# A change to a kernel

A Trainium2 kernel in raw Bass. Each change is traced through the code before it is run; then its result is given, and at the end why.

## The inputs

The reference program's inputs, by name, type and shape:

~~~text
x: float32 [8, 512, 256]
ctx_1024: float32 [8, 1024, 256]
mask_BxSxS2_bk1: bool [8, 512, 1024]
L0_xattn_Wq: float32 [256, 256]
L0_xattn_bq: float32 [256]
L0_xattn_Wk: float32 [256, 256]
L0_xattn_bk: float32 [256]
L0_xattn_Wv: float32 [256, 256]
L0_xattn_bv: float32 [256]
L0_xattn_Wo: float32 [256, 256]
L0_xattn_bo: float32 [256]
L0_ffn_Ws1: float32 [256, 1024]
L0_ffn_bs1: float32 [1024]
L0_ffn_Ws2: float32 [512, 256]
L0_ffn_bs2: float32 [256]
L0_ffn_We1: float32 [12, 256, 1536]
L0_ffn_be1: float32 [12, 1536]
L0_ffn_We2: float32 [12, 768, 256]
L0_ffn_be2: float32 [12, 256]
L0_ffn_Wr: float32 [256, 12]
L0_ffn_br: float32 [12]
~~~

## The kernel

This version passes the check below. Parts that the changes do not touch are left out, as marked.

~~~python
import concourse.bass as bass
from concourse import mybir
from contextlib import ExitStack
FP32, FP16, BF16 = mybir.dt.float32, mybir.dt.float16, mybir.dt.bfloat16
I32, U32, U8 = mybir.dt.int32, mybir.dt.uint32, mybir.dt.uint8
ALU, ACT, AX = mybir.AluOpType, mybir.ActivationFunctionType, mybir.AxisListType
P = 128
B, TQ, TK, D = 8, 512, 1024, 256
H, DH = 16, 16
QT = TQ // P
DT = D // P
N = B * TQ
# ... lines 13 to 17 left out
E, HS, HR = 12, 512, 768
# ... lines 19 to 23 left out
class Path:
    ONCE = ("cleared", "extras")
    ONLY_MASKED = ("mask_loaded", "mask_ready", "negm")
    def __init__(self, nc, ctx, name, chunks, buffers, masked, before=None):
# ... lines 28 to 30 left out
        self.per = dict(
            x_loaded=16, ctx_loaded=16 * c, res_loaded=16, mask_loaded=16, mask_ready=1,
            ln1_link=2, ve1=1, rstd1=1, xn_ready=1, xT_mm=2, xTh=2, xTl=2, q_mm=2, qf=2, qh=2, ql=2,
            cT_mm=c, cTh=c, cTl=c, k_mm=c, kf=c, kh=c, kl=c, v_mm=c, v_ready=c,
            qstk_w=32, qs_loaded=128, kstk_w=32 * c, kz_loaded=(96 if masked else 128) * c,
            s_mm=32 * c, max_done=32 * c, negm=1, mT_mm=1, mT_ready=1, m_saved=16, m_rows=32,
            st_mm=32 * c, exp_done=32 * c, pv_mm=8 * c, oT_ready=4, oX_mm=4, rec=4, on_ready=4,
            onT_mm=2, onTh=2, onTl=2, o_mm=2, res_ready=1, x1_done=2, ln2_link=2, ve2=1, rstd2=1,
            xn2_ready=1, xn2_saved=16, acc_done=1, x2T_mm=2, x2h=2, x2l=2, r_mm=1, rt_link=5,
            cleared=1, extras=16 * 2 * (buffers + max(buffers, c)))
        if before is None:
            self.passed = ctx.enter_context(nc.semaphore(f"{name}_passed"))
            self.sem = {n: ctx.enter_context(nc.semaphore(f"{name}_{n}")) for n in self.per}
            self.ahead = dict(self.per)
        else:
            self.passed, self.sem = before.passed, before.sem
            self.ahead = {n: before.ahead[n] + before.per[n] * (0 if n in self.ONLY_MASKED else 1 if n in self.ONCE else B)
                          for n in self.per}
    def start_ahead(self, eng):
        for n, s in self.sem.items():
            eng.sem_inc(s, self.ahead[n])
    def until(self, eng, name, count, alone=False):
        if isinstance(count, int) and count <= 0:
            return
        eng.wait_ge(self.sem[name], count + self.ahead[name])
        if alone and not isinstance(count, int):
# ... lines 57 to 64 stand in the diff
    sem, until, of, sem_per = path.sem, path.until, path.of, path.per
    def sb(name, shape, dt):
        return ctx.enter_context(nc.sbuf_tensor(f"{path.name}_{name}", shape, dt))
    xbuf = sb("xbuf", [P, QT, D], FP32)
    xres = sb("xres", [P, QT, D], FP32)
    xn = sb("xn", [P, QT, D], FP32)
    stats = sb("stats", [P, QT, 6], FP32)
    mv = sb("mv", [P, QT, 2], FP32)
    rstd = sb("rstd", [P, QT], FP32)
    xTh = sb("xTh", [P, DT, TQ], FP16)
# ... lines 75 to 87 left out
    V = [sb(f"V{u}", [P, 2, H, 32], FP32) for u in range(nk)]
# ... lines 89 to 106 left out
    x2l = sb("x2l", [P, DT, TQ], FP16)
# ... lines 108 to 110 left out
    topf = sb("topf", [P, QT, 2], FP32)
    if general:
        mask8 = sb("mask8", [P, QT, TK], U8)
        maskb = sb("maskb", [P, QT, TK], BF16)
    psS = [ctx.enter_context(nc.psum_tensor(f"{path.name}_psS{i}", [P, 512], FP32)) for i in range(2)]
    psT = [ctx.enter_context(nc.psum_tensor(f"{path.name}_psT{i}", [P, 512], FP32)) for i in range(2)]
    psV = [ctx.enter_context(nc.psum_tensor(f"{path.name}_psV{i}", [P, 512], FP32)) for i in range(2)]
    psM = [ctx.enter_context(nc.psum_tensor(f"{path.name}_psM{i}", [P, 512], FP32)) for i in range(2)]
    qstk, kstk = scratch["qstk"], scratch["kstk"]
    x_v = io["x"].rearrange("b (t p) d -> b p t d", p=P)
# ... lines 121 to 126 stand in the diff
        if general:
# ... lines 128 to 138 stand in the diff
    block = ctx.enter_context(nc.Block())
    @block.sync
    def _(sp):
        def until_sp(name, count):
            until(sp, name, count, alone=True)
        def load_x(b):
            until_sp("xn_ready", of("xn_ready", b, 0))
            sp.dma_start(xbuf[:], x_v[b]).then_inc(sem["x_loaded"], 16)
        def load_ctx(b, i):
            until_sp("cT_mm", of("cT_mm", b, i))
            sp.dma_start(cbuf[:], c_v[b, path.chunks[i]]).then_inc(sem["ctx_loaded"], 16)
        def load_res(b):
# ... lines 151 to 161 stand in the diff
                for s, part in enumerate((0, 1, 0)):
                    r = 64 * j + DH * s
                    src = qstk[part].rearrange("(t j r) q -> j r t q", j=2, r=DH)
# ... lines 165 to 176 stand in the diff
                for s, part in enumerate((0, 0, 1)):
                    r = 64 * j + DH * s
                    src = kstk[part].rearrange("(t j r) k -> j r t k", j=2, r=DH)
                    sp.dma_start(Kz[kv(u, i)][r:r + DH, :, j, :], src[j]).then_inc(sem["kz_loaded"], 16)
                if not general:
                    r = 64 * j + 49
                    row = scratch["kmask"][bass.ds(b, 1), path.chunks[i] * KC:(path.chunks[i] + 1) * KC]
                    sp.dma_start(Kz[kv(u, i)][r:r + MASK_ROWS, :, j, :],
                                 row.unsqueeze(1).to_broadcast([MASK_ROWS, NPAIR, KC])).then_inc(sem["kz_loaded"], 16)
        def extra_rows():
# ... lines 187 to 205 left out
        def save_xn2(b):
            until_sp("xn2_ready", of("xn2_ready", b, 1))
            sp.dma_start(keep["xn2"][:, bass.ds(b * QT, QT), :], xn2[:]).then_inc(sem["xn2_saved"], 16)
        extra_rows()
        if general:
            with sp.Fori(0, B) as b:
                until_sp("st_mm", of("st_mm", b, 0))
                sp.dma_start(mask8[:], m_v[b]).then_inc(sem["mask_loaded"], 16)
                load_x(b)
                for i in range(C):
# ... lines 216 to 222 stand in the diff
            until_sp("xn2_saved", of("xn2_saved", B, 0))
            return
# ... lines 225 to 245 stand in the diff
        held = [None, None]
        def misc(what, b, reader, k=1):
            bank = MISC[what]
            if held[bank]:
                until(pe, *held[bank])
            held[bank] = (reader, of(reader, b, k))
            return psM[bank]
        def transposes(what, b, src, done, reader):
            for dt in range(DT):
                ps = misc(f"{what}{dt}", b, reader, dt + 1)
                for t in range(QT):
                    mm = nc.tensor.transpose(ps[:, t * P:(t + 1) * P], src[:, t, dt * P:(dt + 1) * P], keep["ident"][:])
                mm.then_inc(sem[done], 1)
# ... lines 259 to 267 left out
        def xT(b):
            until(pe, "xn_ready", of("xn_ready", b, 1))
            transposes("xT", b, xn, "xT_mm", "xTl")
        def cT(b, i):
            until(pe, "ctx_loaded", of("ctx_loaded", b, 16 * (i + 1)))
            ps = misc("cT", b, "cTl", i + 1)
            for dt in range(DT):
                for t in range(2):
                    mm = nc.tensor.transpose(ps[:, dt * KC + t * P:dt * KC + (t + 1) * P],
                                             cbuf[:, t, dt * P:(dt + 1) * P], keep["ident"][:])
            mm.then_inc(sem["cT_mm"], 1)
        def q_proj(b):
            until(pe, "xTl", of("xTl", b, 2))
            for o in range(DT):
# ... lines 282 to 294 stand in the diff
                                   (lambda dt: cTh[:, dt, t * P:(t + 1) * P], lambda dt: cTl[:, dt, t * P:(t + 1) * P]),
                                   (w_cols("Wv", "h", 0, D), w_cols("Wv", "l", 0, D)), D)
            mm.then_inc(sem["v_mm"], 1)
        def scores(b, u, n):
            t, p, c = n // (NPAIR * C), n // C % NPAIR, n % C
            until(pe, "max_done", of("max_done", b, n - 1))
            out = psS[n % 2]
            mm = nc.tensor.matmul(out[:], Qs[u][:, p, t * P:(t + 1) * P], Kz[kv(u, c)][:, p, :, :],
                                  start=True, stop=not general)
            if general:
                for j in range(2):
                    mm = nc.tensor.matmul(out[:, j * KC:(j + 1) * KC], keep["negI"][:],
                                          maskb[:, t, c * KC:(c + 1) * KC], start=False, stop=(j == 1))
            mm.then_inc(sem["s_mm"], 1)
        def stacks_ready(b):
            until(pe, "qs_loaded", of("qs_loaded", b + 1, 0))
            until(pe, "kz_loaded", of("kz_loaded", b + 1, 0))
            if general:
                until(pe, "mask_ready", of("mask_ready", b, 1))
        def mT(b):
            if C == 1:
                until(pe, "max_done", of("max_done", b, 32))
            else:
                until(pe, "negm", of("negm", b, 1))
            ps = misc("mT", b, "mT_ready")
            for t in range(QT):
                mm = nc.tensor.transpose(ps[0:H, t * P:(t + 1) * P], negm[:, t, :], keep["ident"][:])
            mm.then_inc(sem["mT_mm"], 1)
# ... lines 323 to 336 left out
        def weighted(b, u, k):
            g, kb = k // (2 * C), k % (2 * C)
            until(pe, "exp_done", of("exp_done", b, 4 * k + 4))
            if k == 0:
                until(pe, "v_ready", of("v_ready", b, C))
            if kb == 0:
                until(pe, "oT_ready", of("oT_ready", b, g - 1))
            for i in range(4):
                mm = nc.tensor.matmul(psV[g % 2][32 * i:32 * i + 32, :], V[kv(u, kb // 2)][:, kb % 2, 4 * g + i, :],
# ... lines 346 to 348 left out
        def oX(b, g):
            until(pe, "oT_ready", of("oT_ready", b, g + 1))
            ps = misc(f"oX{g}", b, "on_ready", g + 1)
            for t in range(QT):
                mm = nc.tensor.transpose(ps[:, t * P:(t + 1) * P], oT[:, g % 2, t * P:(t + 1) * P], keep["ident"][:])
            mm.then_inc(sem["oX_mm"], 1)
        def onT(b):
            until(pe, "on_ready", of("on_ready", b, GROUPS))
            transposes("onT", b, on, "onT_mm", "onTl")
        def o_proj(b):
            until(pe, "onTl", of("onTl", b, 2))
            for k in range(2):
                ps = misc(f"O{k}", b, "x1_done", k + 1)
                for j in range(2):
                    lo = (2 * k + j) * P
                    mm = split_product(ps[:, j * D:(j + 1) * D],
                                       (lambda dt: onTh[:, dt, lo:lo + P], lambda dt: onTl[:, dt, lo:lo + P]),
                                       (w_cols("Wo", "h", 0, D), w_cols("Wo", "l", 0, D)), D)
                mm.then_inc(sem["o_mm"], 1)
        def x2T(b):
            until(pe, "xn2_ready", of("xn2_ready", b, 1))
            transposes("x2T", b, xn2, "x2T_mm", "x2l")
        def router(b):
            until(pe, "x2l", of("x2l", b, 2))
            ps = misc("R", b, "rt_link")
            for t in range(QT):
                mm = split_product(ps[:, t * E:(t + 1) * E],
                                   (lambda dt: x2h[:, dt, t * P:(t + 1) * P], lambda dt: x2l[:, dt, t * P:(t + 1) * P]),
# ... lines 377 to 383 stand in the diff
                held[:] = last_of(b - 1)
                xT(b)
                for i in range(C):
# ... lines 387 to 393 stand in the diff
                mT(b)
                for k in range(UNITS):
                    for i in range(4):
                        scores_T(b, 0, 4 * k + i)
                    weighted(b, 0, k)
                    if k % (2 * C) == 2 * C - 1:
                        oX(b, k // (2 * C))
                onT(b)
                o_proj(b)
                x2T(b)
                router(b)
            return
# ... lines 406 to 413 stand in the diff
        mT(0)
# ... lines 415 to 449 stand in the diff
            for dt in range(n):
                until(act, after, of(after, b, dt + 1))
                nc.scalar.activation(dst[:, dt, :], psM[MISC[f"{what}{dt}"]][:], ACT.Copy).then_inc(sem[done], 1)
        def xT_high(b):
            until(act, "q_mm", of("q_mm", b, 0))
            high("xT", xTh, b, "xT_mm", "xTh")
        def cT_high(b, i):
            until(act, "v_mm", of("v_mm", b, i))
            until(act, "cT_mm", of("cT_mm", b, i + 1))
            nc.scalar.activation(cTh[:].rearrange("p a k -> p (a k)"), psM[MISC["cT"]][:], ACT.Copy).then_inc(sem["cTh"], 1)
        def q_high(b):
            until(act, "qstk_w", of("qstk_w", b, 0))
            for o in range(DT):
                until(act, "qf", of("qf", b, o + 1))
                nc.scalar.activation(qh[:, o, :], qf[:, o, :], ACT.Copy).then_inc(sem["qh"], 1)
        def k_high(b, i):
            until(act, "kstk_w", of("kstk_w", b, 32 * i))
            until(act, "kf", of("kf", b, i + 1))
            nc.scalar.activation(kh[:].rearrange("p a k -> p (a k)"), kf[:].rearrange("p a k -> p (a k)"),
                                 ACT.Copy).then_inc(sem["kh"], 1)
        def max_T(b):
# ... lines 471 to 478 stand in the diff
                    until(act, "pv_mm", of("pv_mm", b, k + 1 - NPT // 4))
                nc.scalar.activation(PT[:, n % NPT, :], psT[n % 2][:], ACT.Exp).then_inc(sem["exp_done"], 1)
        def out_T(b, g):
            until(act, "oX_mm", of("oX_mm", b, g - 1))
            until(act, "pv_mm", of("pv_mm", b, 2 * C * (g + 1)))
            nc.scalar.activation(oT[:, g % 2, :], psV[g % 2][:], ACT.Copy).then_inc(sem["oT_ready"], 1)
        def onT_high(b):
            until(act, "o_mm", of("o_mm", b, 0))
            high("onT", onTh, b, "onT_mm", "onTh")
        def x2_high(b):
            until(act, "r_mm", of("r_mm", b, 0))
            high("x2T", x2h, b, "x2T_mm", "x2h")
        if general:
            with act.Fori(0, B) as b:
                xT_high(b)
                for i in range(C):
                    cT_high(b, i)
                    if i == 0:
                        q_high(b)
                    k_high(b, i)
                max_T(b)
                for k in range(UNITS):
                    exps(b, k)
                    if k % (2 * C) == 2 * C - 1:
                        out_T(b, k // (2 * C))
                onT_high(b)
                x2_high(b)
            return
# ... lines 507 to 532 stand in the diff
            for dt in range(DT):
                until(dve, after, of(after, b, dt + 1))
                nc.vector.tensor_tensor(dst[:, dt, :], psM[MISC[f"{what}{dt}"]][:], hi[:, dt, :],
                                        ALU.subtract).then_inc(sem[done], 1)
        def moments(b, src, st, mom, link):
            for t in range(QT):
                ins = nc.vector.bn_stats(st[:, t, :], src[:, t, :])
            ins.then_inc(sem[link], 1)
            until(dve, link, of(link, b, 1), alone=True)
            for t in range(QT):
# ... lines 543 to 549 left out
        def ln1_moments(b):
            until(dve, "x_loaded", of("x_loaded", b, 16), alone=True)
            moments(b, xbuf, stats, mv, "ln1_link")
        def ln1(b):
            until(dve, "rstd1", of("rstd1", b, 1))
            until(dve, "xT_mm", of("xT_mm", b, 0))
            normalise(xbuf, mv, rstd, xn).then_inc(sem["xn_ready"], 1)
        def xT_low(b):
            until(dve, "q_mm", of("q_mm", b, 0))
            low("xT", xTl, xTh, b, "xTh", "xTl")
        def cT_low(b, i):
            until(dve, "cTh", of("cTh", b, i + 1))
            nc.vector.tensor_tensor(cTl[:].rearrange("p a k -> p (a k)"), psM[MISC["cT"]][:],
                                    cTh[:].rearrange("p a k -> p (a k)"), ALU.subtract).then_inc(sem["cTl"], 1)
        def q_bias(b):
            for o in range(DT):
                until(dve, "ql", of("ql", b - 1, o + 1))
# ... lines 567 to 579 stand in the diff
                ins = nc.vector.tensor_tensor(V[kv(u, i)][:, t, :, 0:DH],
                                              psM[MISC["V"]][:, t * D:(t + 1) * D].rearrange("p (h r) -> p h r", h=H),
                                              keep["bv"][:].rearrange("p (h r) -> p h r", h=H), ALU.add)
            ins.then_inc(sem["v_ready"], 1)
        def maximum(b, n):
            t, p, c = n // (NPAIR * C), n // C % NPAIR, n % C
            until(dve, "s_mm", of("s_mm", b, n + 1))
            if n == 0:
                until(dve, "mT_mm", of("mT_mm", b, 0))
            src = psS[n % 2][:].rearrange("p (j k) -> p j k", j=2)
            if C == 1:
                nc.vector.tensor_reduce(negm[:, t, 2 * p:2 * p + 2], src, AX.X, ALU.max,
                                        negate=True).then_inc(sem["max_done"], 1)
            else:
                nc.vector.tensor_reduce(mx[:, t, 2 * p:2 * p + 2, c], src, AX.X, ALU.max).then_inc(sem["max_done"], 1)
        def row_max(b):
            if C > 1:
                until(dve, "max_done", of("max_done", b, 32 * C))
                nc.vector.tensor_reduce(negm[:].rearrange("p t h -> p (t h)"), mx[:].rearrange("p t h c -> p (t h) c"),
                                        AX.X, ALU.max, negate=True).then_inc(sem["negm"], 1)
        def normalised_out(b, g):
            k = MISC[f"oX{g}"]
            until(dve, "oX_mm", of("oX_mm", b, g + 1))
            src = psM[k][:].rearrange("p (t i r) -> p t i r", t=QT, i=4)
            until(dve, "on_ready", of("on_ready", b, g))
            nc.vector.reciprocal(rec[:], src[:, :, :, DH]).then_inc(sem["rec"], 1)
            until(dve, "rec", of("rec", b, g + 1))
            if g == 0:
                until(dve, "onT_mm", of("onT_mm", b, 0))
            dst = on.rearrange("p t (h r) -> p t h r", h=H)[:, :, 4 * g:4 * g + 4, :]
            nc.vector.tensor_tensor(dst, src[:, :, :, 0:DH], rec[:].unsqueeze(3).to_broadcast([P, QT, 4, DH]),
                                    ALU.mult).then_inc(sem["on_ready"], 1)
        def onT_low(b):
            until(dve, "o_mm", of("o_mm", b, 0))
            low("onT", onTl, onTh, b, "onTh", "onTl")
        def residual(b):
            until(dve, "res_ready", of("res_ready", b, 1))
            for k in range(2):
                until(dve, "o_mm", of("o_mm", b, k + 1))
                dst = xres[:, 2 * k:2 * k + 2, :].rearrange("p t d -> p (t d)")
                nc.vector.tensor_tensor(dst, psM[MISC[f"O{k}"]][:], dst, ALU.add).then_inc(sem["x1_done"], 1)
        def ln2_moments(b):
            until(dve, "x1_done", of("x1_done", b, 2), alone=True)
            moments(b, xres, stats2, mv2, "ln2_link")
        def ln2(b):
            until(dve, "rstd2", of("rstd2", b, 1))
            until(dve, "x2T_mm", of("x2T_mm", b, 0))
            until(dve, "xn2_saved", of("xn2_saved", b, 0))
            normalise(xres, mv2, rstd2, xn2).then_inc(sem["xn2_ready"], 1)
        def x2_low(b):
            until(dve, "r_mm", of("r_mm", b, 0))
            low("x2T", x2l, x2h, b, "x2h", "x2l")
        def route(b):
            until(dve, "r_mm", of("r_mm", b, 1))
            until(dve, "rt_link", of("rt_link", b, 0))
            nc.vector.tensor_tensor(lg[:], psM[MISC["R"]][:, 0:QT * E].rearrange("p (t e) -> p t e", t=QT),
                                    keep["br"][:].unsqueeze(1).to_broadcast([P, QT, E]), ALU.add).then_inc(sem["rt_link"], 1)
            until(dve, "rt_link", of("rt_link", b, 1), alone=True)
            for t in range(QT):
                ins = nc.vector.max(top[:, t, :], lg[:, t, :])
            ins.then_inc(sem["rt_link"], 1)
            until(dve, "rt_link", of("rt_link", b, 2), alone=True)
            for t in range(QT):
                ins = nc.vector.max_index(topi[:, t, :], top[:, t, :], lg[:, t, :])
            ins.then_inc(sem["rt_link"], 1)
            until(dve, "rt_link", of("rt_link", b, 3))
            nc.vector.tensor_copy(topf[:], topi[:, :, 0:2]).then_inc(sem["rt_link"], 1)
            nc.vector.tensor_tensor(keep["gap"][:, bass.ds(b * QT, QT)], top[:, :, 1], top[:, :, 0], ALU.subtract)
            until(dve, "rt_link", of("rt_link", b, 4))
# ... lines 649 to 652 left out
            ins.then_inc(sem["rt_link"], 1)
        if general:
            with dve.Fori(0, B) as b:
                until(dve, "mask_loaded", of("mask_loaded", b, 16))
                until(dve, "st_mm", of("st_mm", b, 0))
                nc.vector.tensor_copy(maskb[:], mask8[:]).then_inc(sem["mask_ready"], 1)
                ln1_moments(b)
                ln1(b)
                xT_low(b)
                for i in range(C):
# ... lines 663 to 669 stand in the diff
                for g in range(GROUPS):
                    normalised_out(b, g)
                onT_low(b)
                residual(b)
                ln2_moments(b)
                ln2(b)
                x2_low(b)
                route(b)
            return
        for b in range(2):
            ln1_moments(b)
# ... lines 681 to 720 stand in the diff
            until(pool, link, of(link, b, 2))
            until(pool, done, of(done, b, 0), alone=True)
            nc.gpsimd.tensor_scalar(rs[:], mom[:, :, 1], EPS, None, ALU.add).then_inc(sem[half], 1)
            until(pool, half, of(half, b, 1))
            nc.gpsimd.tensor_tensor(rs[:], rs[:], keep["minus_half"][:], ALU.pow).then_inc(sem[done], 1)
        def q_low(b):
            until(pool, "qstk_w", of("qstk_w", b, 0))
            for o in range(DT):
                until(pool, "qh", of("qh", b, o + 1))
                nc.gpsimd.tensor_tensor(ql[:, o, :], qf[:, o, :], qh[:, o, :], ALU.subtract).then_inc(sem["ql"], 1)
        def k_low(b, i):
            until(pool, "kstk_w", of("kstk_w", b, 32 * i))
            until(pool, "kh", of("kh", b, i + 1))
            nc.gpsimd.tensor_tensor(kl[:].rearrange("p a k -> p (a k)"), kf[:].rearrange("p a k -> p (a k)"),
                                    kh[:].rearrange("p a k -> p (a k)"), ALU.subtract).then_inc(sem["kl"], 1)
        def res_bias(b):
            until(pool, "res_loaded", of("res_loaded", b, 16))
            for t in range(QT):
                ins = nc.gpsimd.tensor_tensor(xres[:, t, :], xres[:, t, :], keep["bo"][:], ALU.add)
            ins.then_inc(sem["res_ready"], 1)
        def keep_x1(b):
            until(pool, "x1_done", of("x1_done", b, 2))
            for t in range(QT):
                ins = nc.gpsimd.tensor_tensor(keep["acc"][:, bass.ds(b * QT + t, 1), :].rearrange("p o d -> p (o d)"),
                                              xres[:, t, :], keep["bs2"][:], ALU.add)
            ins.then_inc(sem["acc_done"], 1)
        def rstd1(b):
            rstd_of(b, mv, "ln1_link", rstd, "rstd1", "ve1")
        def rstd2_(b):
            rstd_of(b, mv2, "ln2_link", rstd2, "rstd2", "ve2")
        for tile in Kz:
            nc.gpsimd.memset(tile[:], 0.0)
        for tile in V:
            nc.gpsimd.memset(tile[:, :, :, DH + 1:32], 0.0)
            ins = nc.gpsimd.memset(tile[:, :, :, DH:DH + 1], 1.0)
        ins.then_inc(sem["cleared"], 1)
        if general:
            with pool.Fori(0, B) as b:
                rstd1(b)
                q_low(b)
                for i in range(C):
                    k_low(b, i)
                res_bias(b)
                rstd2_(b)
                keep_x1(b)
# ... lines 766 to 783 stand in the diff
    inner = ExitStack()
    def sb(name, shape, dt):
        return inner.enter_context(nc.sbuf_tensor(f"setup_{name}", shape, dt))
    def sem(name):
        return ctx.enter_context(nc.semaphore(f"setup_{name}"))
    names = ["Wq", "Wk", "Wv", "Wo"]
    raw = [sb(f"raw{w}", [P, DT, D], FP32) for w in names]
    raw_r = sb("rawWr", [P, DT, E], FP32)
    raw_b = sb("raw_b", [4, P], FP32)
    mask_row = sb("mask_row", [B, TK], U8)
    kmask = sb("kmask", [B, TK], FP16)
    zeros = sb("zeros", [P, 4 * D], FP32)
    WORDS, LASTW = TK // 4, KC // 4
    mask8 = sb("mask8", [P, B, QT, WORDS], I32)
    sums = sb("sums", [P, B, WORDS], I32)
    first = sb("first", [P, B, LASTW], I32)
    first4 = sb("first4", [P, B, LASTW], I32)
    diff = sb("diff", [P, B, WORDS], I32)
# ... lines 802 to 813 left out
    def _(sp):
# ... lines 815 to 823 left out
        for b in range(B):
            sp.dma_start(first[:, b, :].bitcast(U8), io["mask"][b, 0, TK - KC:TK].partition_broadcast(P)).then_inc(mask_loaded, 16)
# ... lines 826 to 835 left out
        with sp.Fori(0, ROWS // (4 * P)) as i:
# ... lines 837 to 844 left out
    def _(pool):
# ... lines 846 to 862 left out
        pool.wait_ge(mask_loaded, 16 * (B + 1))
        for b in range(B):
# ... lines 865 to 897 left out
    def _(dve):
# ... lines 899 to 911 left out
        dve.wait_ge(mask_loaded, 16 * (B + 1))
        then(nc.vector.tensor_scalar(first4[:], first[:], 2, None, ALU.logical_shift_left))
        dve.wait_ge(summed, (QT - 1) * B)
# ... lines 915 to 946 left out
def scratch_tensors(nc):
    def dram(name, shape, dt):
        return nc.dram_tensor(name, shape, dt).ap()
    return dict(qstk=dram("qstk", [2, D, TQ], FP16), kstk=dram("kstk", [2, D, KC], FP16),
                xs=dram("expert_in", [ROWS, D], FP32), ys=dram("expert_out", [ROWS, D], FP32),
                max_rows=dram("max_rows", [H, TQ], FP16), kmask=dram("kmask_rows", [B, TK], FP16), q_rows=dram("q_rows", [DH, TQ], FP16),
# ... lines 953 to 955 left out
NBLK = (2 * N + E * (NB - 1)) // NB
# ... lines 957 to 959 left out
class Stage:
    def __init__(self, nc, ctx, name, pairs):
        self.pairs = pairs
        self.per = dict(x_loaded=16, xT_mm=1, xh=1, xl=1, h_mm=pairs, gelu=pairs, act=pairs, acth=pairs,
                        actl=pairs, y_mm=1, y_ready=1, y_stored=16)
        self.ahead = dict(self.per)
        self.passed = ctx.enter_context(nc.semaphore(f"{name}_passed"))
        self.sem = {n: ctx.enter_context(nc.semaphore(f"{name}_{n}")) for n in self.per}
    start_ahead, until, of = Path.start_ahead, Path.until, Path.of
def feed_forward(nc, io, keep, scratch, shared, expert):
# ... lines 970 to 982 left out
    first = sb("first", [P, E], FP32)
# ... lines 984 to 1030 left out
    def of(stage, name, m, k=0):
        return stage.of(name, m, k)
    def table(eng, which, e, most):
        return eng.value_load(which[0:1, bass.ds(e, 1)], min_val=0, max_val=most)
    def experts(eng, before, body):
        eng.wait_ge(table_ready, 1)
        with eng.Fori(0, E // 2) as half:
            for u in range(2):
                e = half * 2 + u
                n = table(eng, blocks_i, e, N // NB)
                at = table(eng, first_i, e, NBLK - 1)
                if before:
                    before(e, u)
                def own(t):
                    with eng.If(t < n):
                        body(u, nc.s_assert_within(at + t, 0, NBLK - 1, skip_runtime_bounds_check_because=
                                                   "t < n, and an expert's last block is within all experts' blocks"))
                with eng.Fori(0, FEW) as t:
                    own(t)
                with eng.If(n > FEW):
                    with eng.Fori(FEW, N // NB) as t:
                        own(t)
    def shared_blocks(eng, body):
        with eng.Fori(0, N // NB - 1) as m:
            body(m, True)
        body(N // NB - 1, False)
    block = ctx.enter_context(nc.Block())
    @block.sync
    def _(sp):
# ... lines 1060 to 1064 left out
        def until(stage, name, count):
            stage.until(sp, name, count, alone=True)
# ... lines 1067 to 1070 left out
        with sp.Fori(0, N // NB - 1) as m:
# ... lines 1072 to 1091 left out
    def _(pool):
        def wait_alone(sem, count):
            pool.wait_ge(sem, count)
            if not isinstance(count, int):
# ... lines 1096 to 1151 left out
        def used(e):
            done = table(pool, first_i, e - 1, NBLK)
            expert.until(pool, "y_ready", done, alone=True)
        with pool.Fori(1, E // 2 - 1) as half:
# ... lines 1156 to 1171 left out
    def _(pe):
# ... lines 1173 to 1188 left out
        def ffn(stage, m, wa, wb, more):
# ... lines 1190 to 1201 left out
            if more:
# ... lines 1203 to 1214 left out
        shared_blocks(pe, lambda m, more: ffn(shared, m, s1, s2, more))
# ... lines 1216 to 1221 left out
    def _(act):
# ... lines 1223 to 1231 left out
        def ffn(stage, m, bias, more):
# ... lines 1233 to 1246 left out
            if more:
                row_high(stage, m + 1)
        row_high(shared, 0)
        shared_blocks(act, lambda m, more: ffn(shared, m, bs1T, more))
# ... lines 1251 to 1256 left out
    def _(dve):
# ... lines 1258 to 1275 left out
        then(nc.vector.tensor_tensor(first[:], cum[:], blocks[:], ALU.subtract))
        nc.vector.tensor_copy(first_i[:, 0:E], first[:])
        then(nc.vector.tensor_copy(first_i[:, E:E + 1], cum[:, E - 1:E]))
        dve.sem_inc(table_ready, 1)
        then(nc.vector.tensor_scalar(first[:], first[:], float(NB), None, ALU.mult))
        then(nc.vector.tensor_tensor(place[:], psR[:, 0:NT * E].rearrange("p (t e) -> p t e", e=E),
                                     run[at][:, PAD - 1:PAD - 1 + NT, :], ALU.add))
        then(nc.vector.tensor_tensor(place[:], place[:], first[:].unsqueeze(1).to_broadcast([P, NT, E]), ALU.add))
# ... lines 1284 to 1295 left out
        def ffn(stage, m, bias, more, result):
# ... lines 1297 to 1311 left out
            if more:
# ... lines 1313 to 1321 left out
        shared_blocks(dve, lambda m, more: ffn(shared, m, bs1T, more, add_shared))
# ... lines 1323 to 1356 left out
_INS = dict(x="x", ctx="ctx_1024", mask="mask_BxSxS2_bk1", Wq="L0_xattn_Wq", bq="L0_xattn_bq", Wk="L0_xattn_Wk",
# ... lines 1358 to 1360 left out
def kernel(**inputs):
# ... lines 1362 to 1371 left out
    io["out"] = nc.dram_tensor("out_0_dram", (B, TQ, D), FP32, kind="ExternalOutput").ap()
# ... lines 1373 to 1375 left out
~~~

## The check

Each version is built for the chip and then run in the instruction-level simulator with its race detector on. The run must end, and the outputs must be finite and agree with the reference within bounds. A version can fail by a data race, a semaphore race, a deadlock, NaN or inf, wrong values, a read of memory that it has not written, or a refusal by the build. The simulator fills memory that was never written with NaN and refuses most reads of bytes that still belong to an earlier tile.

## Change 1, to the kernel above

~~~diff
--- before.py
+++ after.py
@@ -57,8 +57,8 @@
             eng.sem_inc(self.passed, 1)
     def of(self, name, b, k):
         return b * self.per[name] + k
-MISC = dict(oX0=0, oX1=1, oX2=0, mT=1, oX3=0, xT0=1, xT1=0, onT0=1, onT1=0, cT=1, O0=0, O1=1,
-            Q0=0, Q1=1, K=0, V=1, x2T0=0, x2T1=1, R=0)
+MISC = dict(oX3=1, cT=0, xT0=1, xT1=0, onT0=1, onT1=0, oX0=1, K=0, O0=1, O1=0, Q0=1, Q1=0,
+            mT=1, oX1=0, x2T0=1, x2T1=0, oX2=1, V=0, R=1)
 def attention(nc, path, io, keep, scratch):
     ctx = ExitStack()
     C, NB, general = path.nc_, path.buffers, path.masked
@@ -121,6 +121,7 @@
     c_v = io["ctx"].rearrange("b (c t p) d -> b c p t d", p=P, t=2)
     m_v = io["mask"].rearrange("b (t p) k -> b p t k", p=P)
     UNITS = 2 * C * GROUPS
+    SCORES = (0, 0, 7, 7, 6, 6, 6, 0)
     def kv(u, c):
         return c if general else u
     def batches(eng, body):
@@ -128,11 +129,14 @@
             with eng.Fori(0, B) as b:
                 body(b, 0)
             return
-        with eng.Fori(0, B // 2 - 1) as pair:
-            body(pair * 2, 0)
+        body(0, 0)
+        with eng.Fori(0, (B - 4) // 2) as pair:
             body(pair * 2 + 1, 1)
-        body(B - 2, 0)
-        body(B - 1, 1)
+            body(pair * 2 + 2, 0)
+        for b in range(B - 3, B):
+            body(b, b % 2)
+    def first(b):
+        return isinstance(b, int) and b == 0
     def follows(b, n):
         return not isinstance(b, int) or b + n < B
     nc.disable_value_cache = general
@@ -151,11 +155,12 @@
             until_sp("acc_done", of("acc_done", b, 0))
             until_sp("xn2_ready", of("xn2_ready", b, 0))
             sp.dma_start(xres[:], x_v[b]).then_inc(sem["res_loaded"], 16)
-        def stack_q(b, u):
+        def write_q(b):
             until_sp("qs_loaded", of("qs_loaded", b, 0))
             for part, (tile, done) in enumerate(((qh, "qh"), (ql, "ql"))):
                 until_sp(done, of(done, b, DT))
                 sp.dma_start(qstk[part].rearrange("(o p) q -> p o q", p=P), tile[:]).then_inc(sem["qstk_w"], 16)
+        def stack_q(b, u):
             until_sp("qstk_w", of("qstk_w", b, 32))
             until_sp("st_mm", of("st_mm", b - NB + 1, 0))
             for j in range(2):
@@ -165,12 +170,13 @@
                     sp.dma_start(Qs[u][r:r + DH, :, :], src[j]).then_inc(sem["qs_loaded"], 16)
                 r = 64 * j + 48
                 sp.dma_start(Qs[u][r:r + 1, :, :], scratch["zero_row"][:, 0:NPAIR, :]).then_inc(sem["qs_loaded"], 16)
-        def stack_k(b, u, i):
+        def write_k(b, i):
             n = sem_per["kz_loaded"] // C
             until_sp("kz_loaded", of("kz_loaded", b, n * i))
             for part, (tile, done) in enumerate(((kh, "kh"), (kl, "kl"))):
                 until_sp(done, of(done, b, i + 1))
                 sp.dma_start(kstk[part].rearrange("(o p) k -> p o k", p=P), tile[:]).then_inc(sem["kstk_w"], 16)
+        def stack_k(b, u, i):
             until_sp("kstk_w", of("kstk_w", b, 32 * (i + 1)))
             until_sp("st_mm", of("st_mm", b - NB + 1, 0))
             for j in range(2):
@@ -216,7 +222,9 @@
                     load_ctx(b, i)
                     if i == 0:
                         load_res(b)
+                        write_q(b)
                         stack_q(b, 0)
+                    write_k(b, i)
                     stack_k(b, 0, i)
                 max_rows(b, 0)
                 save_xn2(b)
@@ -225,21 +233,31 @@
         for b in range(2):
             load_x(b)
             load_ctx(b, 0)
-            stack_q(b, b)
-            stack_k(b, b, 0)
+            write_q(b)
+            write_k(b, 0)
+            if b == 0:
+                stack_q(b, b)
+                stack_k(b, b, 0)
+        load_x(2)
+        load_ctx(2, 0)
         max_rows(0, 0)
         def slot(b, u):
+            if follows(b, 1):
+                stack_q(b + 1, 1 - u)
+                stack_k(b + 1, 1 - u, 0)
+            if follows(b, 3):
+                load_x(b + 3)
+                load_ctx(b + 3, 0)
             if follows(b, 2):
-                load_x(b + 2)
-                load_ctx(b + 2, 0)
+                write_k(b + 2, 0)
+                write_q(b + 2)
+            if not first(b):
+                save_xn2(b - 1)
             load_res(b)
             if follows(b, 1):
                 max_rows(b + 1, 1 - u)
-            if follows(b, 2):
-                stack_q(b + 2, u)
-                stack_k(b + 2, u, 0)
-            save_xn2(b)
         batches(sp, slot)
+        save_xn2(B - 1)
         until_sp("xn2_saved", of("xn2_saved", B, 0))
     @block.tensor
     def _(pe):
@@ -282,13 +300,14 @@
                 ps = misc(f"Q{o}", b, "qf", o + 1)
                 split_product(ps[:], (w_cols("Wq", "h", o * P, P), w_cols("Wq", "l", o * P, P)),
                               (lambda dt: xTh[:, dt, :], lambda dt: xTl[:, dt, :]), TQ).then_inc(sem["q_mm"], 1)
-        def kv_proj(b, i):
+        def k_proj(b, i):
             until(pe, "cTl", of("cTl", b, i + 1))
             ps = misc("K", b, "kf", i + 1)
             for o in range(DT):
                 mm = split_product(ps[:, o * KC:(o + 1) * KC], (w_cols("Wk", "h", o * P, P), w_cols("Wk", "l", o * P, P)),
                                    (lambda dt: cTh[:, dt, :], lambda dt: cTl[:, dt, :]), KC)
             mm.then_inc(sem["k_mm"], 1)
+        def v_proj(b, i):
             ps = misc("V", b, "v_ready", i + 1)
             for t in range(2):
                 mm = split_product(ps[:, t * D:(t + 1) * D],
@@ -377,7 +396,7 @@
                                    (w_cols("Wr", "h", 0, E), w_cols("Wr", "l", 0, E)), E)
             mm.then_inc(sem["r_mm"], 1)
         def last_of(b):
-            return [("rt_link", of("rt_link", b, 1)), ("x2l", of("x2l", b, 2))]
+            return [("x2l", of("x2l", b, 2)), ("rt_link", of("rt_link", b, 1))]
         until(pe, "extras", sem_per["extras"])
         if general:
             with pe.Fori(0, B) as b:
@@ -387,7 +406,8 @@
                     cT(b, i)
                     if i == 0:
                         q_proj(b)
-                    kv_proj(b, i)
+                    k_proj(b, i)
+                    v_proj(b, i)
                 stacks_ready(b)
                 for n in range(32 * C):
                     scores(b, 0, n)
@@ -406,8 +426,9 @@
         for b in range(2):
             xT(b)
             cT(b, 0)
+            k_proj(b, 0)
             q_proj(b)
-            kv_proj(b, 0)
+            v_proj(b, 0)
         stacks_ready(0)
         for n in range(32):
             scores(0, 0, n)
@@ -415,35 +436,56 @@
         for bank in held:
             until(pe, *bank)
         def slot(b, u):
-            held[:] = last_of(b - 1)
+            if not isinstance(b, int) or b == B - 3:
+                held[:] = [("v_ready", of("v_ready", b + 1, 1)), ("on_ready", of("on_ready", b - 1, 3))]
+            done = 0
             for i in range(4):
                 scores_T(b, u, i)
-            if follows(b, 1):
-                stacks_ready(b + 1)
             for k in range(UNITS):
-                for i in range(4):
-                    if k + 1 < UNITS:
+                if k == 2 and follows(b, 1):
+                    stacks_ready(b + 1)
+                more = SCORES[k] if follows(b, 1) else 0
+                for i in range(max(4, more)):
+                    if i < 4 and k + 1 < UNITS:
                         scores_T(b, u, 4 * (k + 1) + i)
-                    if follows(b, 1):
-                        scores(b + 1, 1 - u, 4 * k + i)
+                    if i < more:
+                        scores(b + 1, 1 - u, done + i)
+                done += more
                 weighted(b, u, k)
-                if k in (3, 5, 7):
-                    oX(b, (k - 3) // 2)
-            if follows(b, 1):
-                mT(b + 1)
-            oX(b, 3)
+                if k == 0 and not first(b):
+                    until(pe, "rt_link", of("rt_link", b - 2, 1))
+                    oX(b - 1, 3)
+                if k == 0 and follows(b, 2):
+                    cT(b + 2, 0)
+                if k == 1 and follows(b, 2):
+                    xT(b + 2)
+                if k == 2 and not first(b):
+                    onT(b - 1)
+                if k == 3:
+                    oX(b, 0)
+                if k == 3 and follows(b, 2):
+                    k_proj(b + 2, 0)
+                if k == 4 and not first(b):
+                    o_proj(b - 1)
+                if k == 5 and follows(b, 2):
+                    q_proj(b + 2)
+                if k == 6 and follows(b, 1):
+                    mT(b + 1)
+                if k == 6:
+                    oX(b, 1)
+                if k == 6 and not first(b):
+                    x2T(b - 1)
+            oX(b, 2)
             if follows(b, 2):
-                xT(b + 2)
-            onT(b)
-            if follows(b, 2):
-                cT(b + 2, 0)
-            o_proj(b)
-            if follows(b, 2):
-                q_proj(b + 2)
-                kv_proj(b + 2, 0)
-            x2T(b)
-            router(b)
+                v_proj(b + 2, 0)
+            if not first(b):
+                router(b - 1)
         batches(pe, slot)
+        oX(B - 1, 3)
+        onT(B - 1)
+        o_proj(B - 1)
+        x2T(B - 1)
+        router(B - 1)
     @block.scalar
     def _(act):
         def high(what, dst, b, after, done, n=DT):
@@ -471,8 +513,8 @@
             until(act, "m_rows", of("m_rows", b, 0))
             until(act, "mT_mm", of("mT_mm", b, 1))
             nc.scalar.activation(mT16[:], psM[MISC["mT"]][0:H, :], ACT.Copy).then_inc(sem["mT_ready"], 1)
-        def exps(b, k):
-            for i in range(4):
+        def exps(b, k, these=range(4)):
+            for i in these:
                 n = 4 * k + i
                 until(act, "st_mm", of("st_mm", b, n + 1))
                 if i == 0:
@@ -507,26 +549,33 @@
         for b in range(2):
             xT_high(b)
             cT_high(b, 0)
+            k_high(b, 0)
             q_high(b)
-            k_high(b, 0)
         max_T(0)
         def slot(b, u):
             for k in range(UNITS):
-                exps(b, k)
+                exps(b, k, (0, 1))
+                if k == 1 and follows(b, 2):
+                    cT_high(b + 2, 0)
+                if k == 2 and follows(b, 2):
+                    xT_high(b + 2)
+                if k == 3 and not first(b):
+                    onT_high(b - 1)
+                if k == 7 and follows(b, 1):
+                    max_T(b + 1)
+                if k == 7 and not first(b):
+                    x2_high(b - 1)
+                exps(b, k, (2, 3))
                 if k in (2, 4, 6):
                     out_T(b, (k - 2) // 2)
+                if k == 4 and follows(b, 2):
+                    k_high(b + 2, 0)
+                if k == 6 and follows(b, 2):
+                    q_high(b + 2)
             out_T(b, 3)
-            if follows(b, 1):
-                max_T(b + 1)
-            if follows(b, 2):
-                xT_high(b + 2)
-            onT_high(b)
-            if follows(b, 2):
-                cT_high(b + 2, 0)
-                q_high(b + 2)
-                k_high(b + 2, 0)
-            x2_high(b)
         batches(act, slot)
+        onT_high(B - 1)
+        x2_high(B - 1)
     @block.vector
     def _(dve):
         def low(what, dst, hi, b, after, done):
@@ -567,13 +616,14 @@
                 until(dve, "q_mm", of("q_mm", b, o + 1))
                 nc.vector.tensor_scalar(qf[:, o, :], psM[MISC[f"Q{o}"]][:], keep["bqk"][:, o:o + 1], DH ** -0.5,
                                         ALU.add, ALU.mult).then_inc(sem["qf"], 1)
-        def k_bias(b, u, i):
+        def k_bias(b, i):
             until(dve, "kl", of("kl", b, i))
             until(dve, "k_mm", of("k_mm", b, i + 1))
             for o in range(DT):
                 ins = nc.vector.tensor_scalar(kf[:, o, :], psM[MISC["K"]][:, o * KC:(o + 1) * KC],
                                               keep["bqk"][:, 2 + o:3 + o], None, ALU.add)
             ins.then_inc(sem["kf"], 1)
+        def v_bias(b, u, i):
             until(dve, "pv_mm", of("pv_mm", b - NB + 1, 0))
             until(dve, "v_mm", of("v_mm", b, i + 1))
             for t in range(2):
@@ -663,7 +713,8 @@
                     cT_low(b, i)
                     if i == 0:
                         q_bias(b)
-                    k_bias(b, 0, i)
+                    k_bias(b, i)
+                    v_bias(b, 0, i)
                 for n in range(32 * C):
                     maximum(b, n)
                 row_max(b)
@@ -681,40 +732,62 @@
             ln1(b)
             xT_low(b)
             cT_low(b, 0)
+            k_bias(b, 0)
             q_bias(b)
-            k_bias(b, b, 0)
+            v_bias(b, b, 0)
         for n in range(32):
             maximum(0, n)
-        row_max(0)
         def slot(b, u):
+            done = 0
+            if follows(b, 2):
+                ln1_moments(b + 2)
+                ln1(b + 2)
             for k in range(UNITS):
-                if follows(b, 1):
-                    for i in range(4):
-                        maximum(b + 1, 4 * k + i)
-                if k in (3, 5, 7):
-                    normalised_out(b, (k - 3) // 2)
-                if k == 4 and follows(b, 2):
-                    ln1_moments(b + 2)
-                if k == 6 and follows(b, 2):
-                    ln1(b + 2)
-            if follows(b, 1):
-                row_max(b + 1)
-            normalised_out(b, 3)
+                more = SCORES[k] if follows(b, 1) else 0
+                for i in range(more):
+                    if i == 2:
+                        between(b, k)
+                    maximum(b + 1, done + i)
+                if more <= 2:
+                    between(b, k)
+                done += more
+            if not first(b):
+                x2_low(b - 1)
+            normalised_out(b, 2)
             if follows(b, 2):
-                xT_low(b + 2)
-            onT_low(b)
+                v_bias(b + 2, u, 0)
+            if not first(b):
+                route(b - 1)
+        def between(b, k):
+            if not first(b):
+                if k == 1:
+                    normalised_out(b - 1, 3)
+                if k == 3:
+                    onT_low(b - 1)
+                if k == 5:
+                    residual(b - 1)
+                    ln2_moments(b - 1)
+                if k == 6:
+                    ln2(b - 1)
+            if k in (4, 7):
+                normalised_out(b, (k - 4) // 3)
             if follows(b, 2):
-                cT_low(b + 2, 0)
-            residual(b)
-            ln2_moments(b)
-            if follows(b, 2):
-                q_bias(b + 2)
-            ln2(b)
-            if follows(b, 2):
-                k_bias(b + 2, u, 0)
-            x2_low(b)
-            route(b)
+                if k == 1:
+                    cT_low(b + 2, 0)
+                if k == 2:
+                    xT_low(b + 2)
+                if k == 4:
+                    k_bias(b + 2, 0)
+                if k == 6:
+                    q_bias(b + 2)
         batches(dve, slot)
+        normalised_out(B - 1, 3)
+        onT_low(B - 1)
+        residual(B - 1)
+        ln2_moments(B - 1)
+        ln2(B - 1)
+        x2_low(B - 1)
+        route(B - 1)
     @block.gpsimd
     def _(pool):
         def rstd_of(b, mom, link, rs, done, half):
@@ -766,18 +839,25 @@
             return
         for b in range(2):
             rstd1(b)
+            k_low(b, 0)
             q_low(b)
-            k_low(b, 0)
         def slot(b, u):
             if follows(b, 2):
                 rstd1(b + 2)
-            res_bias(b)
-            rstd2_(b)
+            if not first(b):
+                res_bias(b - 1)
+            if follows(b, 2):
+                k_low(b + 2, 0)
+            if not first(b):
+                rstd2_(b - 1)
             if follows(b, 2):
                 q_low(b + 2)
-                k_low(b + 2, 0)
-            keep_x1(b)
+            if not first(b):
+                keep_x1(b - 1)
         batches(pool, slot)
+        res_bias(B - 1)
+        rstd2_(B - 1)
+        keep_x1(B - 1)
     nc.disable_value_cache = False
     ctx.close()
 def setup(nc, ctx, io, keep, scratch, path_list):
~~~

### Trace

1. The hunks in order, with B=8, C=1 and NB=2 on the unmasked path.
 - `MISC`: new map of psM banks 0/1.
 - `SCORES` sums to 7+7+6+6+6=32; new `first(b)`; `batches` is now 0, then the loop, then B-3..B-1.
 - SP: `write_q`/`write_k` split from `stack_q`/`stack_k`; loads three ahead, stacks one ahead, `save_xn2` one late.
 - PE: `k_proj`/`v_proj` split; `last_of` swapped; slot mixes b-1, b, b+1, b+2; new `held` seed.
 - ACT: `exps` in halves with work between; DVE: `k_bias`/`v_bias` split, `between`, `row_max` calls gone; Pool reordered, tails after every loop.

2. Does every batch occur once, in bounds? `(B - 4) // 2` is 2, so pairs 0,1 give b=1,2,3,4 with u=1,0,1,0; then 5,6,7 with u=1,0,1. In the loop `follows(b, 3)` is always true, and its last index is 4+3=7. At b=5, `follows(5,3)` is false. `first` is false for loop values, whose least is 1, so b-1≥0. `keep["xn2"]`, `acc` and `gap` slices therefore stay in range.

3. Is a count negative? `rt_link` of(b-2,1) at b=1 is -5+1=-4, plus ahead 5 gives 1, met from the start. That is right, since no router has run.

4. psM order in PE slot b. Bank 1: oX3(b-1), xT0, onT0, oX0, O0, Q0, mT, x2T0, oX2, R. Bank 0: cT, xT1, onT1, K, O1, Q1, oX1, x2T1, V. Is the reset right? At entry bank 0 was last V(b+1), and the seed names `v_ready` of(b+1,1). Bank 1 was last R(b-2), yet the seed names `on_ready` of(b-1,3). The gap is closed by `until(pe, "rt_link", of("rt_link", b - 2, 1))` directly before `oX(b - 1, 3)`, bank 1's first use. Slot 0 ends with router skipped and oX2(0), V(2) held: the same seed at b=1. Slots 6 and 7 keep the Python tracking. The tail's oX3(7) waits for held rt_link(6,1).

5. Masked path: x2T1 is bank 0 and R bank 1, matching the swapped `last_of`. K and V now share bank 0, so `v_proj` waits for `kf`; `k_mm` is already incremented and DVE runs `k_bias` before `v_bias`. oX2 and oX3 share bank 1; oX3 waits for `on_ready` of(b,3), which needs only oX2. Both close.

6. Can ACT's insertions deadlock PE? By the unchanged two-bank psT scheme, scores_T(4k+4) needs about 4k+3 exps; that wait is in omitted lines. Work between exps (k,1) and (k,2) must then need PE only through iteration k-1. k=1 cT_high: cT at k=0. k=2 xT_high: xT at 1. k=3 onT_high: onT at 2. k=7 max_T and x2_high: mT, x2T at 6. All hold. `out_T` after k=2,4,6 needs weighted 1,3,5 and `oX_mm` of(b,-1), of(b,0), of(b,1): oX2(b-1), oX3(b-1) at k=0, oX0(b) at k=3. They hold.

7. k_high after exps(4) needs `kf`, from `between(b,4)`, reached after 14+2=16 maxima. PE iteration 4 issues scores 14 and 15 at i=0,1, after scores_T 20 and 21, which need only exps through (4,3). Closed. q_high after exps(6) needs maxima 26+2=28: scores 26, 27 likewise at i=0,1. Before `q_bias`, `ln2(b-1)` needs Pool's rstd2; Pool is past k_low, whose `kh` came at k=4. q_low comes later in Pool, so no cycle.

8. PE's own bank waits against DVE. k=1 xT0/xT1 need normalised_out(b-1,3)/cT_low in between(1). k=2 needs xT_low. k=3 needs onT_low after nine maxima, scores 7,8 issued. k=4 O0/O1 need normalised_out(b,0)/k_bias. k=5 needs residual(b-1), with xres loaded in SP slot b-1. k=6 x2T0 needs mT_ready from ACT k=7, whose first exps use scores_T 28,29 already issued; x2T1 needs on_ready of(b,2) from between(7), and oX1 precedes it. End: oX2 and V need x2_low; R needs normalised_out(b,2). None waits for later PE work.

9. SP slot b: does `stack_q(b+1)` overwrite live data? It waits `st_mm` of(b,0), so b-1's reads of Qs[1-u] and Kz[1-u] are done. PE's `stacks_ready(b+1)` at k=2 precedes the first nonzero SCORES entry. `write_k(b+2)` waits `kz_loaded` of(b+2,0), so kstk has been read; write_q likewise. In the prologue write_q(1) follows stack_q(0), and stack_q(1) comes in slot 0. The DMA increments stay separate because SP waits `qstk_w` of(b,32) between batches; waiting for the full count is what the Trainium skill's DMA page requires.

10. SP's tail in slot b: save_xn2(b-1) waits for ln2(b-1) in DVE slot b. load_res(b) waits `acc_done` of(b,0), meaning keep_x1(b-1) in Pool slot b, after q_low(b+2), whose `qh` arrives after ACT k=6. max_rows(b+1) follows and PE needs its rows only in slot b+1. Slot 1: keep_x1(0) needs residual(0), whose load_res(0) was slot 0. No cycle. Inside `max_rows` is left out.

11. Single buffers with longer lives. cTh/cTl(b+2) live until v_proj; cT_high(b+3) waits `v_mm` of(b+3,0), and cT_low waits behind cTh. xbuf: load_x(b+3) waits for xn_ready of b+2. V[u]: v_bias(b+2) waits `pv_mm` of(b+1,0), all of b. xn2: ln2(b-1) waits for the save of b-2. oT[1]: out_T(b,1) waits for oX3(b-1). `on`: normalised_out(b,0) waits for onT(b-1). xres: load_res(b) waits for both readers of b-1. kf and qf wait for kl and ql.

12. Does removing `row_max(0)` lose negm? For C=1 its body is empty and `maximum` writes negm; mT waits `max_done` 32. Masked retains it. `between` is defined before `batches(dve, slot)` calls slot. No SBUF tensor is added and operands keep their engines.

13. Forecast: no cycle, unordered reuse or wrong index appears. The riskiest access is oX3(b-1) writing bank 1 after R(b-2) under a seed that omits it; the explicit `rt_link` wait closes it. Remaining doubt lies in omitted waits in `max_rows` and `scores_T`. A pass is expected.

Verdict before the run: it passes the check (chance of passing: 85 in 100).

### Result

The version passed the check.

## Why change 1 passed

A near version failed with a data race:

~~~text
PsumBankConflict: PSUM bank conflict (core 0): PE WRITE(fast_psM1) and the earlier DVE READ(fast_psM1) both use PSUM bank 7, partitions 0-31, and nothing orders them: the earlier instruction is DVE instruction #143 and engine PE is only synchronized with DVE instructions through #141.
Prior Instruction I-4275 : DVE TensorTensor wait:S[fast_rec]>=7 out=[dt.float32@fast_on_set+128:[[1024, 128], [256, 4], [1, 64]]] in=[dt.float32@fast_psM1_set:[[512, 128], [32, 16], [1, 16]], dt.float32@fast_rec_set:[[16, 128], [1, 16], [0, 16]]] op=AluOpType.mult  update:S[fast_on_ready]++1
[cut]
~~~

From that version to this one:

~~~diff
--- before.py
+++ after.py
@@ -438,5 +438,5 @@
         def slot(b, u):
             if not isinstance(b, int) or b == B - 3:
-                held[:] = [("v_ready", of("v_ready", b + 1, 1)), ("rt_link", of("rt_link", b - 2, 1))]
+                held[:] = [("v_ready", of("v_ready", b + 1, 1)), ("on_ready", of("on_ready", b - 1, 3))]
             done = 0
             for i in range(4):
@@ -454,4 +454,5 @@
                 weighted(b, u, k)
                 if k == 0 and not first(b):
+                    until(pe, "rt_link", of("rt_link", b - 2, 1))
                     oX(b - 1, 3)
                 if k == 0 and follows(b, 2):
~~~

The thin spot is psM bank 1 at the start of PE slot 1, where `oX(b - 1, 3)` writes it. Slot 0 skips the router, so the bank's last reader there is `normalised_out(0, 2)`. From slot 2 on, `router(b - 1)` of the slot before wrote the bank last, and the DVE add that raises `rt_link` read it.

The seed `("on_ready", of("on_ready", b - 1, 3))` covers the first case: at b=1 it waits for 3 plus 4 ahead = 7. The added `until(pe, "rt_link", of("rt_link", b - 2, 1))` covers the second.

The near version had only the `rt_link` seed. At b=1 that is -4 plus 5 ahead = 1, met by the start value. Its message names the unprotected reader: DVE #143 waits for `fast_rec` >= 7, which is 4 ahead plus 3, so batch 0, g=2, reading `fast_psM1`; PE was synchronized only through #141. The PE write is likely the transpose of `oX(0, 3)`, since the printed part gives only the prior instruction.

The rule comes from the message: nothing ordered the two accesses to PSUM bank 7, partitions 0-31. The Trainium skill's PSUM page says two engines on one bank and quadrant at once collide on the chip; no chip run is shown.

The trace in hindsight. The forecast was right. Step 4 decided it, naming both waits and noting "router skipped and oX2(0), V(2) held: the same seed at b=1". Its earlier "Bank 1 was last R(b-2)" is false at b=1: the last use is oX2(0), as that later sentence says. Step 3 correctly recounts the `rt_link` wait as 1, met at once.

Step 13 credits only `rt_link` and calls R(b-2) the riskiest reuse; the near version already covered that one, and failed for lack of `on_ready`. The sum 32 in step 1, the recounts 16 and 28 in step 7 and the nine maxima in step 8 hold.

Steps 6 and 10 lean on left-out lines of `scores_T` and `max_rows`; the pass settles those doubts for the simulator only.

To carry over. When a software-pipelined loop replaces tracked bank owners with a fixed seed, find the bank's real last reader on the first trip as well as a middle one; a wait for a stage that the first trip skips may be met by the start value and order nothing.
